# A change to a kernel

A Trainium2 kernel in Tile. Each change is traced through the code before it is run; then its result is given, and at the end why.

## The kernel

This version passes the check below. Parts that the changes do not touch are left out, as marked.

~~~python
from contextlib import ExitStack
import concourse.bass as bass
import concourse.tile as tile
from concourse import mybir
from concourse.masks import make_identity
from concourse._compat import with_exitstack
# ... lines 7 to 12 stand in the diff
LN_EPS = 1e-5
ATT_EPS = 1e-6
# ... lines 15 to 20 stand in the diff
    ctx: ExitStack,
    tc: tile.TileContext,
    x: bass.AP,
    wq: bass.AP,
    bq: bass.AP,
    wk: bass.AP,
    bk: bass.AP,
    wv: bass.AP,
    bv: bass.AP,
    gamma: bass.AP,
    w_gate: bass.AP,
    w_up: bass.AP,
    w_down: bass.AP,
    out: bass.AP,
):
    nc = tc.nc
    B, C, L = x.shape
    FF = w_gate.shape[0]
    P = 128
    T = 2
    GT = T * P
    NG = C // GT
    N = B * NG
    KC = L // P
    NB = FF // 64
    HF = T * FF
    NIC = HF // P
    CB = P // BLK
    NS = NIC + T * L // P
    I32 = mybir.dt.int32
    U16 = mybir.dt.uint16
    ctx.enter_context(tc.manual_schedule())
    const = ctx.enter_context(tc.tile_pool(name="const", bufs=1))
    small = ctx.enter_context(tc.tile_pool(name="small", bufs=3))
# ... lines 55 to 62 stand in the diff
    def group_of(t: bass.AP, n: int) -> bass.AP:
        b, g = divmod(n, NG)
        return t[b, g * GT : (g + 1) * GT, :].rearrange("(p t) d -> p t d", t=T)
# ... lines 66 to 84 stand in the diff
                w[p0 : p0 + 64, 0 : nb * L].rearrange("p (j k) -> p j k", k=L),
                part[rows, :].rearrange("(j p) k -> p j k", p=64),
            )
        wgu_n.append(w)
        load_x(len(wgu_n))
    wqk_n = const.tile([P, 2, KC, L], F32, tag="wqk_n", name="wqk_n")
    nc.sync.dma_start(wqk_n[:, 0], wq.rearrange("(t p) k -> p t k", p=P))
    nc.sync.dma_start(wqk_n[:, 1], wk.rearrange("(t p) k -> p t k", p=P))
    wv_sb = const.tile([P, KC, L + 2], F32, tag="wv", name="wv_sb")
# ... lines 94 to 98 left out
    bqk_col = const.tile([P, 2 * KC], F32, tag="bqk", name="bqk_col")
    nc.sync.dma_start(bqk_col[:, 0:KC], bq.rearrange("(c p) -> p c", p=P))
    nc.sync.dma_start(bqk_col[:, KC:], bk.rearrange("(c p) -> p c", p=P))
    nc.sync.dma_start(wv_sb[:, :, P], bv.rearrange("(c p) -> p c", p=P))
# ... lines 103 to 109 stand in the diff
    load_x(5)
    load_x(6)
    ident = const.tile([P, P], F32, tag="ident", name="ident")
# ... lines 113 to 119 stand in the diff
    nc.scalar.activation(small.tile([P, 1], F32, tag="warm", name="warm"), ident[:, 0:1], AF.Silu)
    def largest(sc: bass.AP, src: bass.AP):
        nc.vector.tensor_reduce(
            sc, src.rearrange("p a (n k) -> p a n k", k=BLK), AX.X, ALU.max, apply_absolute_value=True
        )
    def inverse(sc: bass.AP, nm: str, turned=None) -> bass.AP:
        n = sc.shape[1]
        tag = "invw" if turned is None else "inv"
        inv = small.tile([P, NS * CB], F32, tag=tag, name=f"inv_{nm}", bufs=2)[:, 0:n]
        nc.vector.tensor_scalar(sc, sc, 1.0 / 6.0, MIN_SCALE, ALU.mult, ALU.max)
        if turned is None:
            nc.vector.reciprocal(inv, sc)
# ... lines 132 to 199 stand in the diff
        r = small.tile(shape, F32, tag=f"isq_r{shape}", name=f"isq_r_{nm}")
        nc.vector.tensor_scalar(y.bitcast(I32), v.bitcast(I32), 1, None, ALU.logical_shift_right)
        nc.vector.tensor_scalar(
            y.bitcast(I32), y.bitcast(I32), -1.0, float(0x5F3759DF), ALU.mult, ALU.add
        )
        return y, r
    def inv_sqrt_steps(dst: bass.AP, v: bass.AP, y: bass.AP, r: bass.AP):
        for i in range(3):
            nc.gpsimd.tensor_tensor(r, y, y, ALU.mult)
            nc.gpsimd.tensor_tensor(r, r, v, ALU.mult)
            nc.gpsimd.tensor_scalar(r, r, -0.5, 1.5, ALU.mult, ALU.add)
            nc.gpsimd.tensor_tensor(y if i < 2 else dst, y, r, ALU.mult)
    stats, xnt, xqt, hs, gates = {}, {}, {}, {}, {}
    grams, whole, ready = {}, {}, {}
    def statistics(*ns: int):
        ns = [n for n in ns if n < N]
# ... lines 216 to 218 left out
        mv = small.tile([P, 3 * T, 2], F32, tag="mv", name=f"mv_{ns[0]}")[:, 0:K, :]
        st = small.tile([P, 3 * T, 6], F32, tag="bn", name=f"bn_{ns[0]}", bufs=2)[:, 0:K, :]
        for i, n in enumerate(ns):
# ... lines 222 to 225 left out
        ve = small.tile([P, 3 * T], F32, tag="ve", name=f"ve_{ns[0]}", bufs=2)[:, 0:K]
        nc.vector.tensor_scalar(ve, mv[:, :, 1], LN_EPS, None, ALU.add)
        return ns, mv, ve, inv_sqrt_first(ve, f"ln{ns[0]}")
    def deviations(state):
        if state is None:
            return
        ns, mv, ve, first = state
        K = T * len(ns)
        rstd = small.tile([P, 3 * T], F32, tag="rstd", name=f"rstd_{ns[0]}")[:, 0:K]
        shift = small.tile([P, 3 * T], F32, tag="shift", name=f"shift_{ns[0]}")[:, 0:K]
        nc.gpsimd.tensor_scalar(shift, mv[:, :, 0], -1.0, None, ALU.mult)
        inv_sqrt_steps(rstd, ve, *first)
        nc.gpsimd.tensor_tensor(shift, shift, rstd, ALU.mult)
        for i, n in enumerate(ns):
            part = slice(i * T, (i + 1) * T)
            stats[n] = rstd[:, part], shift[:, part]
    def normalize(n: int):
        if n >= N:
            return
        rstd, shift = stats.pop(n)
        for t in range(T):
            nc.scalar.activation(
# ... lines 248 to 250 left out
                scale=rstd[:, t : t + 1],
                bias=shift[:, t : t + 1],
            )
    def evict(dst: bass.AP, src: bass.AP):
        nc.scalar.copy(dst, src)
    def gram_step(n: int):
        if n >= N:
            return
        b, g = divmod(n, NG)
        if g == 0:
            grams[b] = ps_gr.tile([P, 512], F32, tag="gram", name=f"gram_{b}")
        xn = xns[n % len(xns)]
        for t in range(T):
            for c, o in ((0, 0), (1, L + 1)):
                nc.tensor.matmul(
# ... lines 266 to 269 left out
                    stop=(g == NG - 1 and t == T - 1),
                    skip_group_check=True,
                )
    def turn_xn(n: int):
        if n >= N:
            return
        xn = xns[n % len(xns)]
        tp = ps_tp.tile([P, 512], F32, tag="tp", name=f"tp_xn{n}")
        for c in range(KC):
# ... lines 279 to 300 stand in the diff
        scales[n] = small.tile([P, NS * CB], F32, tag="scs", name=f"scs_{n}", bufs=2)[:, 0 : ng * CB]
        sc = scales[n].rearrange("p (b g) -> p g b", b=CB)
        src = hs.pop(n).rearrange("p (t f) -> p t f", t=T)
        largest(sc[:, 0:NIC, :], src)
# ... lines 305 to 316 stand in the diff
        nc.tensor.transpose(tp[0:n, 0:P], sc, ident)
        st = small.tile([P, P], F32, tag="sct", name=f"sct_{key}", bufs=2)
# ... lines 319 to 325 stand in the diff
            .rearrange("(b g) t -> b (g t)", b=CB)
# ... lines 327 to 371 stand in the diff
            hs[n][:, o : o + nb * 64],
            si[:, :nb, :].rearrange("p j f -> p (j f)"),
# ... lines 374 to 398 stand in the diff
    def open_bank(pool, tag: str):
        od = pool.tile([P, 512], F32, tag=tag, name=f"zero_{tag}")
        nc.tensor.matmul(od, zero[:, 0:P], zero, start=True, stop=True)
        opened[tag] = od
    def keep_busy(count: int):
        for _ in range(count):
            nc.tensor.matmul(opened["at"], zero[:, 0:P], zero, start=True, stop=True)
    def preset(n: int, pool=ps_at, tag: str = "at"):
        m_b = whole[n // NG][1]
        ready[n] = pool.tile([P, T, L], F32, tag=tag, name=f"at_{n}")
        nc.scalar.copy(ready[n], m_b.unsqueeze(1).to_broadcast([P, T, L]))
    def attend(n: int):
        M = whole[n // NG][0]
        xt = xnt.pop(n)
        for t in range(T):
            for c in range(KC):
                nc.tensor.matmul(
                    ready[n][:, t, :],
                    xt[:, c, t * P : (t + 1) * P],
                    M[:, c, :],
                    start=False,
                    stop=(c == KC - 1),
                    skip_group_check=True,
                )
    def gated(n: int, od):
        nc.vector.tensor_tensor(gates[n], gates[n], od, ALU.mult)
    def finish(n: int, adder):
        if n < 0:
            return
        gate = gates.pop(n)
        adder.tensor_tensor(gate, gate, x_last.pop(n), ALU.add)
        to_store.append((n, gate))
    to_store = []
    def store():
        while to_store:
            n, gate = to_store.pop()
            nc.sync.dma_start(group_of(out, n), gate)
    def spread_rows(dst: bass.AP, t: bass.AP, nm: str):
        ps = ps_tp.tile([P, 512], F32, tag="tp", name=f"pb_{nm}")
        for c in range(KC):
            nc.tensor.transpose(
                ps[:, c * P : (c + 1) * P], t[:, c : c + 1].to_broadcast([P, P]), ident
            )
        evict(dst, ps[:, 0:L])
    def attention(b: int):
        gram = grams[b]
        S = alg.tile([P, KC, L + 1], F32, tag="S", name=f"S_{b}")
# ... lines 446 to 466 stand in the diff
                nc.tensor.matmul(
                    ps[:, 0 : L + 1],
                    wqkt[:, k, i * P : (i + 1) * P],
                    S[:, k, :],
                    start=(k == 0),
                    stop=(k == KC - 1),
# ... lines 473 to 480 stand in the diff
            nc.vector.scalar_tensor_tensor(
                prod,
# ... lines 483 to 485 left out
                ALU.mult,
                ALU.mult,
                accum_out=n2[:, i : i + 1],
            )
            nc.vector.tensor_copy(ru[:, i : i + 1], ps[:, L : L + 1])
            if s == 0:
# ... lines 492 to 509 stand in the diff
        yield
        ps = ps_tp.tile([P, KC, L], F32, tag="tp", name=f"pq_{b}")
# ... lines 512 to 517 left out
        evict(R, ps)
        yield
        yield
        r_b = alg.tile([P, L], F32, tag="row", name=f"rb_{b}", bufs=2)
        spread_rows(r_b, r[:, 0:KC], f"r{b}")
        ps = ps_od.tile([P, KC, L], F32, tag="od", name=f"pa_{b}")
        for c in range(KC):
            j = slice(L + c * P, L + (c + 1) * P)
            for k in range(KC):
                nc.tensor.matmul(
# ... lines 528 to 535 stand in the diff
            nc.vector.scalar_tensor_tensor(
                G1[:, c, :], r_b, bqk_col[:, i : i + 1], ps[:, c, :], ALU.mult, ALU.add
            )
# ... lines 539 to 544 stand in the diff
            for k in range(KC):
                nc.tensor.matmul(
                    ps[:, 0 : L + 2],
                    G1[:, k, t * P : (t + 1) * P],
                    wv_sb[:, k, :],
                    start=(k == 0),
# ... lines 551 to 559 stand in the diff
                tg[:, t : t + 1], r[:, t : t + 1], ATT_EPS, ps[:, L + 1 : L + 2], ALU.mult, ALU.add
            )
        nc.vector.reciprocal(tg, tg)
        nc.vector.tensor_scalar(tg, tg, gam, None, ALU.mult)
        MT = alg.tile([P, KC, L + 1], F32, tag="Q", name=f"MT_{b}")
        for t, ps in enumerate(pts):
            d = slice(t * (P + 1), t * (P + 1) + P)
            rest = slice(0, P + 1) if t else slice(P, L + 1)
            nc.vector.scalar_tensor_tensor(
                MT[:, t, d], ps[:, d], tg[:, t : t + 1], ident, ALU.mult, ALU.add
            )
            nc.vector.tensor_scalar(MT[:, t, rest], ps[:, rest], tg[:, t : t + 1], None, ALU.mult)
        yield
        ps = ps_tp.tile([P, KC, L], F32, tag="tp", name=f"pM_{b}")
# ... lines 574 to 577 left out
        M = alg.tile([P, KC, L], F32, tag="M", name=f"M_{b}", bufs=2)
        evict(M, ps)
# ... lines 580 to 589 stand in the diff
            tp = ps_tp.tile([P, 512], F32, tag="tp", name=f"tp_gu{j0}_{c}")
            for j in range(nb):
# ... lines 592 to 598 stand in the diff
        H = P // 2
        ends = small.tile([P, KC, P], F32, tag="ends", name="ends", bufs=1)
        w3 = wdz.rearrange("p (t f) -> p t f", t=KC)
        nc.scalar.copy(ends[:, :, 0:H], w3[:, :, FF - H : FF])
        nc.scalar.copy(ends[:, :, H:P], w3[:, :, 0:H])
        nc.gpsimd.memset(wdt[H:P, half, :], 0.0)
        nc.gpsimd.memset(wdt[0:H, half + 1, :], 0.0)
        for i in range(0, NIC - 1, 2):
            tp = ps_tp.tile([P, 512], F32, tag="tp", name=f"tp_d{i}")
            at = [i + k if i + k < half else i + k + 2 for k in range(2)]
            for k in range(2):
                f0 = at[k] * P if at[k] < half else (at[k] - half - 2) * P + H
                for t in range(KC):
                    nc.tensor.transpose(
                        tp[:, k * L + t * P : k * L + (t + 1) * P], w3[:, t, f0 : f0 + P], ident
                    )
            if at[1] == at[0] + 1:
                evict(wdt[:, at[0] : at[0] + 2, :].rearrange("p i n -> p (i n)"), tp)
            else:
                for k in range(2):
                    evict(wdt[:, at[k], :], tp[:, k * L : (k + 1) * L])
            yield
        tp = ps_tp.tile([P, 512], F32, tag="tp", name="tp_d")
        for t in range(KC):
            nc.tensor.transpose(tp[:, t * P : (t + 1) * P], ends[:, t, :], ident)
        evict(wdt[0:H, half, :], tp[0:H, 0:L])
        evict(wdt[H:P, half + 1, :], tp[H:P, 0:L])
        yield
    wqkt = const.tile([P, KC, 2 * L], F32, tag="wqkt", name="wqkt")
    def turn_qk():
        for c in range(KC):
            tp = ps_tp.tile([P, 512], F32, tag="tp", name=f"tp_qk{c}")
            for s in range(2):
                for t in range(KC):
                    o = s * L + t * P
                    nc.tensor.transpose(
                        tp[:, o : o + P], wqk_n[:, s, t, c * P : (c + 1) * P], ident
                    )
            evict(wqkt[:, c, :], tp)
# ... lines 638 to 655 stand in the diff
    wz = rounded(w0, tw)
    normalize(1)
    xz = rounded(s_x, tx)
    turn_gu(0, wz)
    turn_xq(0, xz)
# ... lines 661 to 670 stand in the diff
    keep_busy(5)
    turn_xq(1, rounded(s_x, tx))
    w2 = scale_gu(2, nc.gpsimd)
# ... lines 674 to 685 stand in the diff
    wz = rounded(w2, tw)
    normalize(3)
# ... lines 688 to 694 stand in the diff
    turn_xn(3)
# ... lines 696 to 824 stand in the diff
            moments = statistics(s + 5, s + 6)
# ... lines 826 to 879 stand in the diff
    'L0_attn_Wq',
    'L0_attn_bq',
# ... lines 882 to 891 left out
def kernel(**inputs):
# ... lines 893 to 899 left out
    for name in _INS:
        a = _np.ascontiguousarray(inputs[name])
        arrays[f"in_{name}_dram"] = a
        args.append(nc.dram_tensor(f"in_{name}_dram", a.shape, _mybir.dt.from_np(a.dtype), kind="ExternalInput").ap())
    for i, (shape, dtype) in enumerate(_OUTS):
        dt = _mybir.dt.from_np(_np.dtype(dtype))
        args.append(nc.dram_tensor(f"out_{i}_dram", shape, dt, kind="ExternalOutput").ap())
# ... lines 907 to 911 left out
~~~

## The check

Each version is built for the chip and then run in the instruction-level simulator with its race detector on. The run must end, and the outputs must be finite and agree with the reference within bounds. A version can fail by a data race, a semaphore race, a deadlock, NaN or inf, wrong values, a read of memory that it has not written, or a refusal by the build. The simulator fills memory that was never written with NaN and refuses most reads of bytes that still belong to an earlier tile. Tile gives a tile its slot at its first write; tiles of one tag take their slots in the order in which the code first writes them, while other ready work may be reordered; a deadlock over slots is found when the kernel is built.

## Change 1, to the kernel above

~~~diff
--- before.py
+++ after.py
@@ -7,6 +7,7 @@
 F32 = mybir.dt.float32
 BF16 = mybir.dt.bfloat16
 F16 = mybir.dt.float16
+F32R = mybir.dt.float32r
 AF = mybir.ActivationFunctionType
 ALU = mybir.AluOpType
 AX = mybir.AxisListType
@@ -15,6 +16,8 @@
 MIN_SCALE = 1e-12
 BLK = 16
 F16_EXPONENT = 0x7C00
+SHORT = 1.0 - 2.0**-13
+STEP = 2.0**12
 DOWN = 1.0 - 3 * 2.0**-24
 @with_exitstack
 def kernel_body(
@@ -55,8 +58,8 @@
     tok = ctx.enter_context(tc.tile_pool(name="tok", bufs=1))
     alg = ctx.enter_context(tc.tile_pool(name="alg", bufs=1))
     ps_tp = ctx.enter_context(tc.tile_pool(name="ps_tp", bufs=2, space=bass.MemoryType.PSUM))
-    ps_gu = ctx.enter_context(tc.tile_pool(name="ps_gu", bufs=2, space=bass.MemoryType.PSUM))
-    ps_od = ctx.enter_context(tc.tile_pool(name="ps_od", bufs=2, space=bass.MemoryType.PSUM))
+    ps_gu = ctx.enter_context(tc.tile_pool(name="ps_gu", bufs=3, space=bass.MemoryType.PSUM))
+    ps_od = ctx.enter_context(tc.tile_pool(name="ps_od", bufs=1, space=bass.MemoryType.PSUM))
     dram = ctx.enter_context(tc.tile_pool(name="dram", bufs=2, space=bass.MemoryType.DRAM))
     ps_at = ctx.enter_context(tc.tile_pool(name="ps_at", bufs=1, space=bass.MemoryType.PSUM))
     ps_gr = ctx.enter_context(tc.tile_pool(name="ps_gr", bufs=1, space=bass.MemoryType.PSUM))
@@ -66,19 +69,20 @@
     x_sb = {}
     def load_x(n: int):
         if n < N:
-            xt = tok.tile([P, T, L], F32, tag="x", name=f"x_{n}", bufs=6)
+            xt = tok.tile([P, T, L], F32, tag="x", name=f"x_{n}", bufs=5)
             nc.sync.dma_start(xt, group_of(x, n))
             x_sb[n] = xt
     x_last = {}
-    def reload_x(n: int):
+    def reload_x(n: int, tag: str = "xl"):
         if 0 <= n < N:
-            x_last[n] = tok.tile([P, T, L], F32, tag="xl", name=f"xl_{n}", bufs=3)
+            x_last[n] = tok.tile([P, T, L], F32, tag=tag, name=f"xl_{n}", bufs=2)
             nc.sync.dma_start(x_last[n], group_of(x, n))
     chunks = [(j0, min(4, NB - j0)) for j0 in range(0, NB, 4)]
     wgu_n = []
     load_x(0)
     for j0, nb in chunks:
-        w = tok.tile([P, HF], F32, tag="h", name=f"wgu_n{j0}", bufs=4)
+        tag, bufs = ("h", 3) if len(wgu_n) < 2 else ("hqt", 1)
+        w = tok.tile([P, HF], F32, tag=tag, name=f"wgu_n{j0}", bufs=bufs)
         rows = slice(j0 * 64, (j0 + nb) * 64)
         for p0, part, queue in ((0, w_gate, nc.sync if j0 else nc.scalar), (64, w_up, nc.sync)):
             queue.dma_start(
@@ -103,7 +107,7 @@
     gam = const.tile([P, 1], F32, tag="gam", name="gam")
     nc.sync.dma_start(gam, gamma.partition_broadcast(P))
     load_x(4)
-    wd_n = tok.tile([P, NS * P], F32, tag="se", name="wd_n", bufs=2)[:, 0:HF]
+    wd_n = tok.tile([P, NS * P], F32, tag="se", name="wd_n", bufs=1)[:, 0:HF]
     nc.sync.dma_start(
         wd_n.rearrange("p (t i) -> p t i", t=KC), w_down.rearrange("(t p) i -> p t i", p=P)
     )
@@ -113,7 +117,7 @@
     make_identity(nc, ident)
     nc.gpsimd.memset(wv_sb[:, :, L + 1 : L + 2], 1.0)
     xns = []
-    for i in range(5):
+    for i in range(4):
         xn = const.tile([P, T, L + 1], F32, tag=f"xn{i}", name=f"xn{i}")
         nc.gpsimd.memset(xn[:, :, L : L + 1], 1.0)
         xns.append(xn)
@@ -132,68 +136,59 @@
         else:
             nc.vector.reciprocal(inv.rearrange("p (g b) -> p g b", b=CB), turned)
         return inv
-    def over(src: bass.AP, inv: bass.AP, F: int, kind: str, nm: str, sc=None):
-        a = src.shape[1]
-        most = T * L if kind == "x" else HF
-        tag, bufs = {"x": ("yx", 2), "h": ("yh", 1), "w": ("hqt", 2)}[kind]
-        y = tok.tile([P, most], F32, tag=tag, name=f"y_{nm}", bufs=bufs)[:, 0:F]
+    def over(y: bass.AP, src: bass.AP, inv: bass.AP):
+        a, n = src.shape[1], inv.shape[1]
         nc.vector.scalar_tensor_tensor(
             y.rearrange("p (a n k) -> p a n k", a=a, k=BLK),
             src.rearrange("p a (n k) -> p a n k", k=BLK),
             DOWN,
-            inv.rearrange("p (a n) -> p a n", a=a).unsqueeze(3).to_broadcast([P, a, F // a // BLK, BLK]),
+            inv.rearrange("p (a n) -> p a n", a=a).unsqueeze(3).to_broadcast([P, a, n // a, BLK]),
             ALU.mult,
             ALU.mult,
         )
-        return sc, y, F, kind, nm
-    def scaled(src: bass.AP, F: int, kind: str, nm: str, multiplier=nc.vector):
-        n, a = F // BLK, src.shape[1]
-        most = T * L if kind == "x" else HF
-        sc = small.tile([P, most // BLK], F32, tag="scx" if kind == "x" else "sch", name=f"sc_{nm}")[:, 0:n]
+    def scaled(src: bass.AP, y: bass.AP, nm: str, multiplier=nc.vector):
+        a = src.shape[1]
+        n = y.shape[1] // BLK
+        sc = small.tile([P, NIC * CB], F32, tag="sch", name=f"sc_{nm}")[:, 0:n]
         largest(sc, src)
         inv = inverse(sc, nm)
         if multiplier is nc.vector:
-            return over(src, inv, F, kind, nm, sc)
-        nc.vector.tensor_scalar(inv, inv, DOWN, None, ALU.mult)
-        y = tok.tile([P, most], F32, tag="hqt", name=f"y_{nm}", bufs=2)[:, 0:F]
-        multiplier.tensor_tensor(
-            y.rearrange("p (a n k) -> p a n k", a=a, k=BLK),
-            src.rearrange("p a (n k) -> p a n k", k=BLK),
-            inv.rearrange("p (a n) -> p a n", a=a).unsqueeze(3).to_broadcast([P, a, n // a, BLK]),
-            ALU.mult,
-        )
-        return sc, y, F, kind, nm
-    def short(state):
-        sc, y, F, kind, nm = state
-        most = T * L if kind == "x" else HF
-        t = tok.tile([P, most], F16, tag="tx" if kind == "x" else "th", name=f"t_{nm}", bufs=2)[:, 0:F]
+            over(y, src, inv)
+        else:
+            nc.vector.tensor_scalar(inv, inv, DOWN, None, ALU.mult)
+            multiplier.tensor_tensor(
+                y.rearrange("p (a n k) -> p a n k", a=a, k=BLK),
+                src.rearrange("p a (n k) -> p a n k", k=BLK),
+                inv.rearrange("p (a n) -> p a n", a=a).unsqueeze(3).to_broadcast([P, a, n // a, BLK]),
+                ALU.mult,
+            )
+        return sc, y, nm
+    def short(y: bass.AP, nm: str):
+        return short_part(grid_tile(y, nm), y, 0, y.shape[1])
+    def grid_tile(y: bass.AP, nm: str):
+        return tok.tile([P, NS * P], F16, tag="t", name=f"t_{nm}", bufs=2)[:, 0 : y.shape[1]]
+    def short_part(t: bass.AP, y: bass.AP, lo: int, hi: int):
         upper = y.bitcast(BF16).rearrange("p (f two) -> p f two", two=2)[:, :, 1]
-        nc.scalar.activation(t, upper, AF.Copy, scale=1.0 + 2.0**-9)
+        nc.scalar.activation(t[:, lo:hi], upper[:, lo:hi], AF.Copy, scale=1.0 + 2.0**-9)
         return t
-    def on_grid(state, t):
-        sc, y, F, kind, nm = state
-        most = T * L if kind == "x" else HF
-        m = tok.tile([P, most], BF16, tag="mx" if kind == "x" else "mh", name=f"m_{nm}")[:, 0:F]
+    def on_grid(t: bass.AP, nm: str):
+        m = tok.tile([P, NS * P], BF16, tag="m", name=f"m_{nm}")[:, 0 : t.shape[1]]
         nc.vector.tensor_scalar(m.bitcast(U16), t.bitcast(U16), F16_EXPONENT, None, ALU.bitwise_and)
         nc.vector.tensor_scalar(m, m.bitcast(F16), 1.0, 96.0, ALU.max, ALU.mult)
         q = t.bitcast(BF16)
         nc.vector.tensor_tensor(q, m, t, ALU.add)
         nc.vector.tensor_tensor(q, q, m, ALU.subtract)
         return q
-    def rounded(state, t, multiplier=nc.vector) -> bass.AP:
-        return rescaled(state, on_grid(state, t), multiplier)
-    def rescaled(state, q, multiplier=nc.vector) -> bass.AP:
-        sc, y, F, kind, nm = state
-        multiplier.tensor_tensor(
+    def rounded(state, t) -> bass.AP:
+        sc, y, nm = state
+        q = on_grid(t, nm)
+        nc.vector.tensor_tensor(
             y.rearrange("p (n k) -> p n k", k=BLK),
             q.rearrange("p (n k) -> p n k", k=BLK),
-            sc.unsqueeze(2).to_broadcast([P, F // BLK, BLK]),
+            sc.unsqueeze(2).to_broadcast([P, sc.shape[1], BLK]),
             ALU.mult,
         )
         return y
-    def inv_sqrt(dst: bass.AP, v: bass.AP, nm: str):
-        first = inv_sqrt_first(v, nm)
-        inv_sqrt_steps(dst, v, *first)
     def inv_sqrt_first(v: bass.AP, nm: str):
         shape = list(v.shape)
         y = small.tile(shape, F32, tag=f"isq_y{shape}", name=f"isq_y_{nm}")
@@ -279,22 +274,21 @@
             for t in range(T):
                 o = c * GT + t * P
                 nc.tensor.transpose(tp[:, o : o + P], xn[:, t, c * P : (c + 1) * P], ident)
-        xt = tok.tile([P, KC, GT], F32, tag="xnt", name=f"xnt_{n}", bufs=11)
+        xt = tok.tile([P, KC, GT], F32, tag="xnt", name=f"xnt_{n}", bufs=10)
         evict(xt.rearrange("p c t -> p (c t)"), tp)
         xnt[n] = xt
     def tokens(n: int) -> bass.AP:
         return xns[n % len(xns)][:, :, 0:L]
     def scale_x(n: int):
-        return scaled(tokens(n), T * L, "x", f"x{n}")
-    def xqt_tile(n: int):
-        tag, bufs = ("gate", 7) if n < 4 else ("xqt", 2)
-        xqt[n] = tok.tile([P, T, KC, P], F32, tag=tag, name=f"xqt_{n}", bufs=bufs)
-        return xqt[n].rearrange("p t c k -> p (t c k)")
+        y = tok.tile([P, T * L], F32, tag="f", name=f"y_x{n}", bufs=2)
+        return scaled(tokens(n), y, f"x{n}")
+    HELD = 4
     def turn_xq(n: int, xq: bass.AP):
         tp = ps_tp.tile([P, 512], F32, tag="tp", name=f"tp_xq{n}")
         for o in range(0, T * L, P):
             nc.tensor.transpose(tp[:, o : o + P], xq[:, o : o + P], ident)
-        evict(xqt_tile(n), tp)
+        xqt[n] = tok.tile([P, T, KC, P], F32, tag=f"xq{n % 3}", name=f"xqt_{n}", bufs=2)
+        evict(xqt[n].rearrange("p t c k -> p (t c k)"), tp)
     scales, spread_sc, turned = {}, {}, {}
     def scale_h(n: int, m: int = N):
         ng = NS if m < N else NIC
@@ -305,12 +299,12 @@
         if m < N:
             largest(sc[:, NIC:, :], tokens(m))
         inv = inverse(scales[n], f"h{n}", sc)
-        inv_x[n] = inv[:, NIC * CB :]
-        return over(src, inv[:, 0 : NIC * CB], HF, "h", f"h{n}")
-    inv_x = {}
-    def scale_x_of(n: int, h: int):
-        return over(tokens(n), inv_x.pop(h), T * L, "x", f"x{n}")
-    def turn_scales(key):
+        y = tok.tile([P, NS * P], F32, tag="y", name=f"y_h{n}", bufs=1)[:, 0 : ng * P]
+        over(y[:, 0:HF], src, inv[:, 0 : NIC * CB])
+        if m < N:
+            over(y[:, HF:], tokens(m), inv[:, NIC * CB :])
+        return y
+    def turn_scales(key, tag: str = "se"):
         sc = scales.pop(key)
         n = sc.shape[1]
         tp = ps_tp.tile([P, 512], F32, tag="tp", name=f"tp_sc{key}")
@@ -319,7 +313,8 @@
         evict(st[0:n, :], tp[0:n, 0:P])
         there = dram.tile([NS * CB, P], F32, tag="there", name=f"there_{key}")
         nc.sync.dma_start(there[0:n, :], st[0:n, :])
-        se = tok.tile([P, NS * P], F32, tag="se", name=f"se_{key}", bufs=2)[:, 0 : n * BLK]
+        most = NS * P if tag == "se" else HF
+        se = tok.tile([P, most], F32, tag=tag, name=f"se_{key}", bufs=1 if tag == "se" else 3)[:, 0 : n * BLK]
         nc.sync.dma_start(
             se,
             there[0:n, :]
@@ -327,45 +322,75 @@
             .unsqueeze(1)
             .to_broadcast([CB, BLK, n * BLK]),
         )
-        se = se.rearrange("p (g t) -> p g t", t=P)
         spread_sc[key] = se
-    def turn_q(kind: str, n: int, q: bass.AP):
+    def turn_q(n: int, q: bass.AP, tag: str = "qt"):
         F = q.shape[1]
-        qt = tok.tile([P, F // P, P], BF16, tag=f"qt{kind}", name=f"qt_{kind}{n}", bufs=2 if kind == "h" else 1)
-        nc.sync.dma_start_transpose(qt, q)
-        turned[kind, n] = qt
+        most = NS if tag == "qt" else NIC
+        qt = tok.tile([P, most, P], BF16, tag=tag, name=f"qt_{n}", bufs=1 if tag == "qt" else 3)
+        nc.sync.dma_start_transpose(qt[:, 0 : F // P, :], q)
+        turned[n] = qt.rearrange("p g t -> p (g t)")
     def rescale_x(n: int, key: int):
-        nc.vector.tensor_tensor(
-            xqt_tile(n),
-            turned.pop(("x", n)).rearrange("p g t -> p (g t)"),
-            spread_sc[key][:, NIC:, :].rearrange("p g t -> p (g t)"),
-            ALU.mult,
-        )
-    def rescale_h(n: int):
-        ht = tok.tile([P, HF], F32, tag="hqt", name=f"hqt_{n}", bufs=2)
-        hqt[n] = ht.rearrange("p (g t) -> p g t", t=P)
-        nc.vector.tensor_tensor(
-            ht,
-            turned.pop(("h", n)).rearrange("p g t -> p (g t)"),
-            spread_sc[n][:, 0:NIC, :].rearrange("p g t -> p (g t)"),
-            ALU.mult,
-        )
-    def gate_up(n: int, t: int, j0: int, nb: int):
+        f = tok.tile([P, T * L], F32, tag="f", name=f"f_{n}", bufs=2)
+        nc.gpsimd.tensor_tensor(f, turned[key][:, HF:], spread_sc[key][:, HF:], ALU.mult)
+        return f
+    def part(n: int, i: int):
+        return tok.tile([P, T * L], F32R, tag=f"xq{i}", name=f"xq{i}_{n}", bufs=2)
+    def part_a(n: int, f: bass.AP):
+        a = part(n, 0)
+        nc.scalar.activation(a, f, AF.Copy, scale=SHORT)
+        xqt[n] = [a]
+    def part_b(n: int, f: bass.AP):
+        b = part(n, 1)
+        nc.gpsimd.tensor_tensor(b, f, xqt[n][0].bitcast(F32), ALU.subtract)
+        xqt[n].append(b)
+    def part_m(n: int):
+        a, b = xqt[n]
+        m = part(n, 2)
+        nc.vector.scalar_tensor_tensor(m, b.bitcast(F32), -STEP, a.bitcast(F32), ALU.mult, ALU.add)
+        xqt[n] = [z.rearrange("p (t c k) -> p t c k", t=T, c=KC) for z in (a, b, m)]
+    def rescale_h(n: int, lo: int = 0, hi: int = HF):
+        if lo == 0:
+            ht = tok.tile([P, HF], F32, tag="hqt", name=f"hqt_{n}", bufs=1)
+            hqt[n] = ht.rearrange("p (g t) -> p g t", t=P)
+        ht = hqt[n].rearrange("p g t -> p (g t)")
+        nc.vector.tensor_tensor(ht[:, lo:hi], turned[n][:, lo:hi], spread_sc[n][:, lo:hi], ALU.mult)
+        if hi == HF:
+            turned.pop(n), spread_sc.pop(n)
+    def gu_begin(n: int, t: int, i: int):
+        j0, nb = chunks[i]
         if n not in hs:
-            hs[n] = tok.tile([P, HF], F32, tag="h", name=f"h_{n}", bufs=4)
-        gu = ps_gu.tile([P, 512], F32, tag="gu", name=f"gu_{n}_{t}_{j0}")
-        for c in range(KC):
+            hs[n] = tok.tile([P, HF], F32, tag="h", name=f"h_{n}", bufs=3)
+        gu = ps_gu.tile([P, 512], F32, tag="gu", name=f"gu_{n}_{t}_{i}")
+        if n <= HELD:
+            pairs = [(xqt[n][:, t, c, :], wp[i, c][:, 0 : nb * P]) for c in range(KC)]
+        else:
+            cols = slice(j0 * P, (j0 + nb) * P)
+            pairs = [(xqt[n][k][:, t, c, :], wgu[k][:, c, cols]) for k in range(2) for c in range(KC)]
+        for k, (x_k, w_k) in enumerate(pairs):
             nc.tensor.matmul(
-                gu[:, : nb * P],
-                xqt[n][:, t, c, :],
-                wgu[:, c, j0 * P : (j0 + nb) * P],
-                start=(c == 0),
-                stop=(c == KC - 1),
-            )
+                gu[:, : nb * P], x_k, w_k, start=(k == 0), stop=(k == len(pairs) - 1), skip_group_check=True
+            )
+        if n > HELD:
+            nc.scalar.activation(gu[:, : nb * P], gu[:, : nb * P], AF.Copy, scale=1.0 + 1.0 / STEP)
+        return n, t, i, gu
+    def gu_end(state):
+        n, t, i, gu = state
+        j0, nb = chunks[i]
+        if n > HELD:
+            cols = slice(j0 * P, (j0 + nb) * P)
+            for c in range(KC):
+                nc.tensor.matmul(
+                    gu[:, : nb * P],
+                    xqt[n][2][:, t, c, :],
+                    wgu[2][:, c, cols],
+                    start=False,
+                    stop=(c == KC - 1),
+                    skip_group_check=True,
+                )
         pair = gu[:, : nb * P].rearrange("p (j s f) -> p j s f", s=2, f=64)
-        si = tok.tile([P, 4, 64], F32, tag="si", name=f"si_{n}_{t}_{j0}", bufs=3)
+        si = tok.tile([P, 4, 64], F32, tag="si", name=f"si_{n}_{t}_{i}", bufs=3)
         nc.scalar.activation(si[:, :nb, :], pair[:, :, 0, :], AF.Silu)
-        up = tok.tile([P, 4, 64], F32, tag="up", name=f"up_{n}_{t}_{j0}", bufs=3)
+        up = tok.tile([P, 4, 64], F32, tag="up", name=f"up_{n}_{t}_{i}", bufs=3)
         nc.scalar.copy(up[:, :nb, :], pair[:, :, 1, :])
         o = t * FF + j0 * 64
         nc.gpsimd.tensor_tensor(
@@ -374,25 +399,27 @@
             up[:, :nb, :].rearrange("p j f -> p (j f)"),
             ALU.mult,
         )
-    hqt = {}
-    def down(n: int):
-        od = ps_od.tile([P, T, L], F32, tag="od", name=f"dn_{n}")
+    def gate_up(n: int, t: int, i: int):
+        gu_end(gu_begin(n, t, i))
+    hqt, ods = {}, {}
+    def down(n: int, part: int, parts: int = 2, banks=None):
         half = NIC // T
-        for t in range(T):
-            for i in range(half + 1):
-                nc.tensor.matmul(
-                    od[:, t, :],
-                    hqt[n][:, t * half + i, :],
-                    wdt[:, t * (half + 1) + i, :],
-                    start=(i == 0),
-                    stop=(i == half),
-                )
+        t, i = divmod(part, parts)
+        if n not in ods:
+            ods[n] = ps_od.tile([P, T, L], F32, tag="od", name=f"dn_{n}")
+        size = (half + 1) // parts
+        for i in range(i * size, (i + 1) * size):
+            nc.tensor.matmul(
+                ods[n][:, t, :],
+                hqt[n][:, t * half + i, :],
+                wdt[:, t * (half + 1) + i, :],
+                start=(i == 0),
+                stop=(i == half),
+            )
+    def gate_of(n: int):
+        gates[n] = tok.tile([P, T, L], F32, tag="gate", name=f"gate_{n}", bufs=6)
+        nc.scalar.activation(gates[n], ods.pop(n), AF.Silu)
         hqt.pop(n)
-        return od
-    def gate_of(n: int, od):
-        gate = tok.tile([P, T, L], F32, tag="gate", name=f"gate_{n}", bufs=7)
-        nc.scalar.activation(gate, od, AF.Silu)
-        gates[n] = gate
     zero = alg.tile([P, 512], BF16, tag="zero", name="zero")
     nc.gpsimd.memset(zero, 0.0)
     opened = {}
@@ -446,21 +473,19 @@
         evict(S[:, 0, :], gram[:, 0 : L + 1])
         evict(S[:, 1, P : L + 1], gram[:, L + 1 : L + 2 + P])
         yield
-        yield
-        yield
         ps = ps_tp.tile([P, 512], F32, tag="tp", name=f"pS_{b}")
         nc.tensor.transpose(ps[:, 0:P], S[:, 0, P:L], ident)
         evict(S[:, 1, 0:P], ps[:, 0:P])
         u_b = alg.tile([P, L], F32, tag="row", name=f"ub_{b}", bufs=2)
         spread_rows(u_b, S[:, :, L], f"u{b}")
+        yield
         n2 = small.tile([P, 2 * KC], F32, tag="n2", name=f"n2_{b}", bufs=1)
         ru = small.tile([P, 2 * KC], F32, tag="ru", name=f"ru_{b}", bufs=1)
         Q = alg.tile([P, KC, L], F32, tag="Q", name=f"Q_{b}")
         yield
-        yield
         xs = []
         for i, (pool, tag) in enumerate(
-            ((ps_od, "od"), (ps_tp, "tp"), (ps_tp, "tp"), (ps_od, "od"))
+            ((ps_tp, "tp"), (ps_tp, "tp"), (ps_gu, "gu"), (ps_od, "od"))
         ):
             ps = pool.tile([P, 512], F32, tag=tag, name=f"px_{b}_{i}")
             for k in range(KC):
@@ -473,8 +498,6 @@
                 )
             xs.append(ps)
         yield
-        yield
-        yield
         for i, ps in enumerate(xs):
             s, t = divmod(i, KC)
             prod = alg.tile([P, L], F32, tag="prod", name=f"prod_{b}_{i}")
@@ -492,18 +515,17 @@
                 nc.vector.scalar_tensor_tensor(
                     Q[:, t, :], u_b, bqk_col[:, i : i + 1], ps[:, 0:L], ALU.mult, ALU.add
                 )
-        yield
         r = small.tile([P, 2 * KC], F32, tag="r", name=f"r_{b}", bufs=1)
         nc.vector.tensor_tensor(r, ru, nb_col, ALU.add)
         nc.vector.tensor_tensor(ru, ru, r, ALU.add)
         nc.vector.tensor_tensor(ru, ru, bqk_col, ALU.mult)
         nc.vector.tensor_tensor(n2, n2, ru, ALU.add)
         inv = small.tile([P, 2 * KC], F32, tag="invn", name=f"inv_{b}", bufs=1)
-        inv_sqrt(inv, n2, f"n{b}")
+        first = inv_sqrt_first(n2, f"n{b}")
+        yield
+        yield
+        inv_sqrt_steps(inv, n2, *first)
         nc.gpsimd.tensor_tensor(r, r, inv, ALU.mult)
-        yield
-        yield
-        yield
         yield
         for t in range(KC):
             nc.vector.tensor_scalar(Q[:, t, :], Q[:, t, :], inv[:, t : t + 1], None, ALU.mult)
@@ -528,8 +550,6 @@
                     ps[:, c, :], wqkt[:, k, j], R[:, k, :], start=(k == 0), stop=(k == KC - 1)
                 )
         yield
-        yield
-        yield
         G1 = alg.tile([P, KC, L], F32, tag="G1", name=f"G1_{b}")
         for c in range(KC):
             i = KC + c
@@ -539,6 +559,7 @@
             nc.vector.tensor_scalar(
                 G1[:, c, :], G1[:, c, :], inv[:, i : i + 1], 1.0, ALU.mult, ALU.add
             )
+        yield
         pts = []
         for t in range(KC):
             ps = ps_tp.tile([P, 512], F32, tag="tp", name=f"pm_{b}_{t}")
@@ -551,9 +572,6 @@
                     stop=(k == KC - 1),
                 )
             pts.append(ps)
-        yield
-        yield
-        yield
         tg = small.tile([P, KC], F32, tag="tg", name=f"tg_{b}", bufs=1)
         for t, ps in enumerate(pts):
             nc.vector.scalar_tensor_tensor(
@@ -580,10 +598,11 @@
         m_b = alg.tile([P, L], F32, tag="mrow", name=f"mb_{b}", bufs=2)
         spread_rows(m_b, MT[:, :, P], f"m{b}")
         whole[b] = M, m_b
-    wgu = const.tile([P, KC, NB * P], F32, tag="wgu", name="wgu")
+    wgu = [const.tile([P, KC, NB * P], F32R, tag=f"wgu{i}", name=f"wgu{i}") for i in range(3)]
+    wp = {}
     def scale_gu(i: int, multiplier):
-        nb = chunks[i][1]
-        return scaled(wgu_n[i][:, 0 : nb * L].unsqueeze(1), nb * L, "w", f"gu{i}", multiplier)
+        y = wgu_n[i][:, 0 : chunks[i][1] * L]
+        return scaled(y.unsqueeze(1), y, f"gu{i}", multiplier)
     def turn_gu(i: int, wz):
         j0, nb = chunks[i]
         for c in range(KC):
@@ -592,7 +611,28 @@
                 nc.tensor.transpose(
                     tp[:, j * P : (j + 1) * P], wz[:, j * L + c * P : j * L + (c + 1) * P], ident
                 )
-            evict(wgu[:, c, j0 * P : (j0 + nb) * P], tp[:, : nb * P])
+            wp[i, c] = tok.tile([P, 512], F32, tag="gate", name=f"wp_{i}_{c}", bufs=6)
+            evict(wp[i, c][:, : nb * P], tp[:, : nb * P])
+    def split_gu(i: int, tag: str = "y"):
+        j0, nb = chunks[i]
+        cols = slice(j0 * P, (j0 + nb) * P)
+        if tag == "y":
+            rest = tok.tile([P, NS * P], F32, tag=tag, name=f"rest_{i}", bufs=1)
+            rest = [rest[:, c * 512 : c * 512 + nb * P] for c in range(KC)]
+        else:
+            rest = [tok.tile([P, T * L], F32, tag=tag, name=f"rest_{i}_{c}", bufs=2)[:, 0 : nb * P] for c in range(KC)]
+        c_, d_, m_ = ([w[:, c, cols] for c in range(KC)] for w in wgu)
+        for c in range(KC):
+            nc.scalar.activation(c_[c], wp[i, c][:, 0 : nb * P], AF.Copy, scale=SHORT)
+            nc.gpsimd.tensor_tensor(rest[c], wp[i, c][:, 0 : nb * P], c_[c].bitcast(F32), ALU.subtract)
+        yield
+        for c in range(KC):
+            nc.scalar.activation(d_[c], rest[c], AF.Copy, scale=STEP)
+            nc.gpsimd.tensor_tensor(rest[c], d_[c].bitcast(F32), c_[c].bitcast(F32), ALU.subtract)
+        yield
+        for c in range(KC):
+            nc.scalar.activation(m_[c], rest[c], AF.Copy, scale=1.0 / STEP)
+        yield
     wdt = const.tile([P, NIC + 1, L], F32, tag="wdt", name="wdt")
     def turn_d(wdz):
         half = NIC // T
@@ -638,18 +678,20 @@
     nb_col = const.tile([P, 2 * KC], F32, tag="nb", name="nb_col")
     def spread_biases():
         nc.gpsimd.tensor_scalar(nb_col, bqk_col, float(C), None, ALU.mult)
+    def short_of(state):
+        return short(state[1], state[2])
     def pieces(n: int, i: int):
         for t in range(T):
-            gate_up(n, t, *chunks[i])
+            gate_up(n, t, i)
     open_bank(ps_at, "at")
     deviations(statistics(0))
     w0 = scale_gu(0, nc.vector)
     normalize(0)
-    tw = short(w0)
+    tw = short_of(w0)
     moments = statistics(1)
     s_x = scale_x(0)
     deviations(moments)
-    tx = short(s_x)
+    tx = short_of(s_x)
     gram_step(0)
     turn_xn(0)
     keep_busy(9)
@@ -661,10 +703,10 @@
     w1 = scale_gu(1, nc.gpsimd)
     s_x = scale_x(1)
     moments = statistics(2)
-    gate_up(0, 0, *chunks[0])
-    tx = short(s_x)
-    tw = short(w1)
-    gate_up(0, 1, *chunks[0])
+    gate_up(0, 0, 0)
+    tx = short_of(s_x)
+    tw = short_of(w1)
+    gate_up(0, 1, 0)
     deviations(moments)
     gram_step(1)
     turn_xn(1)
@@ -674,12 +716,12 @@
     pieces(1, 0)
     wz = rounded(w1, tw)
     normalize(2)
-    tw = short(w2)
+    tw = short_of(w2)
     turn_gu(1, wz)
     moments = statistics(3)
     s_x = scale_x(2)
     deviations(moments)
-    tx = short(s_x)
+    tx = short_of(s_x)
     gram_step(2)
     turn_xn(2)
     pieces(0, 1)
@@ -688,7 +730,7 @@
     pieces(1, 1)
     turn_xq(2, rounded(s_x, tx))
     s_x = scale_x(3)
-    tx = short(s_x)
+    tx = short_of(s_x)
     moments = statistics(4, 5, 6)
     pieces(2, 0)
     gram_step(3)
@@ -696,129 +738,132 @@
     xz = rounded(s_x, tx)
     deviations(moments)
     turn_gu(2, wz)
-    wd = scaled(wd_n.unsqueeze(1), HF, "w", "d")
+    wd = scaled(wd_n.unsqueeze(1), wd_n, "d")
     pieces(2, 1)
     normalize(4)
     pieces(0, 2)
-    td = short(wd)
+    td = short_of(wd)
     turn_xq(3, xz)
     s_x = scale_x(4)
-    tx = short(s_x)
+    tx = short_of(s_x)
+    parts = split_gu(0)
+    next(parts)
     pieces(1, 2)
+    next(parts)
     wdz = rounded(wd, td)
     turn_qk()
     wd_turns = turn_d(wdz)
     pieces(2, 2)
+    next(parts)
     load_x(7)
     load_x(8)
-    h_state = scale_h(0)
+    parts = split_gu(1)
+    next(parts)
+    y_h = scale_h(0)
     normalize(5)
-    gate_up(3, 0, *chunks[0])
+    gate_up(3, 0, 0)
     next(wd_turns)
-    gate_up(3, 1, *chunks[0])
-    th = short(h_state)
+    next(wd_turns)
+    gate_up(3, 1, 0)
+    th = short(y_h, "h0")
+    next(wd_turns)
     next(wd_turns)
     gram_step(4)
     turn_xn(4)
+    next(parts)
+    for _ in wd_turns:
+        pass
     turn_scales(0)
     turn_xq(4, rounded(s_x, tx))
-    turn_q("h", 0, on_grid(h_state, th))
-    gate_up(3, 0, *chunks[1])
-    next(wd_turns)
-    gate_up(3, 1, *chunks[1])
-    next(wd_turns)
-    h_state = 1, scale_h(1, 5)
-    th = short(h_state[1])
+    turn_q(0, on_grid(th, "h0"))
+    gate_up(3, 0, 1)
+    gate_up(3, 1, 1)
+    y_h = scale_h(1, 5)
+    th = short(y_h, "h1")
     spread_biases()
-    gate_up(3, 0, *chunks[2])
-    next(wd_turns)
-    gate_up(3, 1, *chunks[2])
-    next(wd_turns)
+    gate_up(3, 0, 2)
+    next(parts)
+    gate_up(3, 1, 2)
     gram_step(5)
-    s_x = scale_x_of(5, 1)
-    tx = short(s_x)
     turn_xn(5)
     turn_scales(1)
-    turn_q("h", 1, on_grid(h_state[1], th))
-    turn_q("x", 5, on_grid(s_x, tx))
+    rescale_h(0)
+    turn_q(1, on_grid(th, "h1"))
     load_x(9)
-    rescale_h(0)
     normalize(6)
     moments = statistics(7, 8)
     att = None
     def turn():
         if att:
             next(att, None)
-    def close(f: int, adder):
-        if f in ready:
-            gated(f, ready.pop(f))
-            finish(f, adder)
+    def close(f: int):
+        gated(f, ready.pop(f))
+        finish(f, nc.gpsimd)
     for s in range(3, N - 1):
         load_x(s + 7)
-        reload_x(s - 7)
+        reload_x(s - 6)
+        f = s - 7
         more_x = s + 3 < N
-        now = [s - 1] if s < N - 3 else [s - 1, s] if s == N - 3 else [s]
-        before = [s - 2] if s < N - 2 else [s - 2, s - 1]
-        work = []
-        def take(h: int):
-            work.append((h, scale_h(h, s + 3)))
-        pieces(s + 1, 0)
+        pairs = [(s + 1, t, i) for i in range(len(chunks)) for t in range(T)]
+        turn()
+        u0 = gu_begin(*pairs[0])
+        if f >= 0:
+            preset(f)
+        xs = rescale_x(s + 2, s - 2) if 4 < s + 2 < N else None
+        if s == 3:
+            parts = split_gu(2, "f")
+            next(parts)
         gram_step(s + 3)
-        pieces(s + 1, 1)
         if more_x and (s + 3) % NG == NG - 1:
             att = attention((s + 3) // NG)
         turn()
-        take(now[0])
-        if s == 3:
-            pieces(s + 1, 2)
-            for _ in wd_turns:
-                pass
-        if s < N - 2:
-            ths = [short(h_state) for h, h_state in work]
-        if s > 3:
-            pieces(s + 1, 2)
+        y_h = scale_h(s - 1, s + 3)
+        th = grid_tile(y_h, f"h{s - 1}")
+        u1 = gu_begin(*pairs[1])
+        gu_end(u0)
+        if xs is not None:
+            part_a(s + 2, xs)
         if s % 2:
             deviations(moments)
+        u2 = gu_begin(*pairs[2])
+        gu_end(u1)
+        if xs is not None:
+            part_b(s + 2, xs)
+        if s == 3:
+            next(parts)
+            for q in range(2 * T):
+                down(0, q)
+            gate_of(0)
+        if f >= 0:
+            attend(f)
+        turn_xn(s + 3)
+        short_part(th, y_h, 0, FF)
+        u3 = gu_begin(*pairs[3])
+        gu_end(u2)
+        short_part(th, y_h, FF, HF)
         turn()
-        close(s - 8, nc.gpsimd)
-        for h in now[1:]:
-            take(h)
-            ths.append(short(work[-1][1]))
+        rescale_h(s - 2)
         if more_x:
-            s_x = scale_x_of(s + 3, now[0])
-            tx = short(s_x)
-        if 4 < s + 2 < N:
-            rescale_x(s + 2, s - 2)
-        if s == N - 3:
-            rescale_h(before.pop())
-        if s % NG < NG - 1:
-            turn_xn(s + 3)
+            short_part(th, y_h, HF, NS * P)
+        if xs is not None:
+            part_m(s + 2)
+        if f >= 0:
+            close(f)
+        u4 = gu_begin(*pairs[4])
+        gu_end(u3)
+        turn_scales(s - 1)
+        down(s - 2, 0)
+        u5 = gu_begin(*pairs[5])
+        gu_end(u4)
+        down(s - 2, 1)
+        turn_q(s - 1, on_grid(th, f"h{s - 1}"))
         turn()
-        if s >= 7:
-            preset(s - 7)
-        od = down(s - 3)
-        for h in now:
-            turn_scales(h)
-        if s % NG == NG - 1:
-            turn_xn(s + 3)
-        turn()
-        gate_of(s - 3, od)
-        if s >= 7:
-            attend(s - 7)
-        turn()
-        if s == N - 2:
-            ths = [short(h_state) for h, h_state in work]
-            turn()
-            rescale_h(before[0])
-        for (h, h_state), th in zip(work, ths):
-            turn_q("h", h, on_grid(h_state, th))
-        if s < N - 2:
-            turn()
-        if more_x:
-            turn_q("x", s + 3, on_grid(s_x, tx))
-        if s < N - 2:
-            for h in before:
-                rescale_h(h)
+        gu_end(u5)
+        if s == 3:
+            next(parts)
+        down(s - 2, 2)
+        down(s - 2, 3)
+        gate_of(s - 2)
         store()
         normalize(s + 4)
         if s % 2 == 0:
@@ -826,54 +871,62 @@
         turn()
     n = N - 1
     f = n - 7
-    turn()
-    turn()
-    od = down(n - 3)
-    while next(att, att) is not att:
+    for _ in att:
         pass
-    gate_of(n - 3, od)
-    rescale_h(n - 2)
-    close(f - 1, nc.gpsimd)
-    h_state = scale_h(n)
-    store()
-    banks = (ps_at, "at"), (ps_gr, "gram"), (ps_gu, "gu"), (ps_gu, "gu")
+    y_h = scale_h(n - 1)
+    th = short(y_h, f"h{n - 1}")
+    turn_scales(n - 1, "h")
+    banks = (ps_at, "at"), (ps_gr, "gram"), (ps_gu, "gu"), (ps_gu, "gu"), (ps_gu, "gu")
     for bank in banks[1:]:
         open_bank(*bank)
-    reload_x(f)
     reload_x(f + 1)
-    for i in range(f + 2, N):
+    reload_x(f + 2, "f")
+    for i in range(f + 3, N):
         x_last[i] = x_sb[i]
-    for i in range(3):
+    for i in range(5):
         preset(f + i, *banks[i])
-    th = short(h_state)
-    preset(f + 3, *banks[3])
-    od = down(n - 2)
+    for i in range(5):
+        attend(f + i)
+    close(f)
+    close(f + 1)
+    store()
+    turn_q(n - 1, on_grid(th, f"h{n - 1}"), "h")
+    rescale_h(n - 2)
+    y_h = scale_h(n)
+    th = short(y_h, f"h{n}")
+    preset(f + 5, *banks[0])
     turn_scales(n)
-    gate_of(n - 2, od)
-    turn_q("h", n, on_grid(h_state, th))
+    for q in range(2 * T):
+        down(n - 2, q)
+    gate_of(n - 2)
+    close(f + 2)
+    store()
+    turn_q(n, on_grid(th, f"h{n}"))
+    close(f + 3)
+    close(f + 4)
+    store()
     rescale_h(n - 1)
-    for i in range(4):
-        attend(f + i)
-        close(f + i, nc.gpsimd)
-        store()
-        preset(f + i + 4, *banks[i])
-    od = down(n - 1)
-    rescale_h(n)
-    gate_of(n - 1, od)
-    for i in (4, 5):
-        attend(f + i)
-        close(f + i, nc.gpsimd)
+    preset(f + 6, *banks[1])
+    preset(f + 7, *banks[2])
+    attend(f + 5)
+    for q in range(2 * T):
+        down(n - 1, q)
+    gate_of(n - 1)
+    close(f + 5)
     store()
-    od = down(n)
-    gate_of(n, od)
-    attend(n - 1)
-    close(n - 1, nc.gpsimd)
+    attend(f + 6)
+    attend(f + 7)
+    rescale_h(n, 0, (NIC // T + 1) * P)
+    rescale_h(n, (NIC // T + 1) * P)
+    close(f + 6)
     store()
-    attend(n)
-    at, gate, x_n = ready.pop(n), gates.pop(n), x_last.pop(n)
+    gate = tok.tile([P, T, L], F32, tag="gate", name=f"gate_{n}", bufs=6)
     for t in range(T):
-        nc.vector.tensor_tensor(gate[:, t, :], gate[:, t, :], at[:, t, :], ALU.mult)
-        nc.vector.tensor_tensor(gate[:, t, :], gate[:, t, :], x_n[:, t, :], ALU.add)
+        for q in range(2):
+            down(n, t * 2 + q)
+        nc.scalar.activation(gate[:, t, :], ods[n][:, t, :], AF.Silu)
+        nc.vector.tensor_tensor(gate[:, t, :], gate[:, t, :], ready[n][:, t, :], ALU.mult)
+        nc.vector.tensor_tensor(gate[:, t, :], gate[:, t, :], x_last[n][:, t, :], ALU.add)
         nc.sync.dma_start(group_of(out, n)[:, t, :], gate[:, t, :])
 _INS = [
     'L0_attn_x',
~~~

### Trace

1. The diff in order.
- F32R, SHORT and STEP are added.
- PSUM: ps_gu goes 2 to 3 banks, ps_od 2 to 1.
- SBUF tags: x 6 to 5; xl 3 to 2; h 4 to 3; wgu_n chunk 2 moves to "hqt" (1 slot); wd_n "se" 2 to 1; xns 5 to 4.
- `over`/`scaled`/`short`/`rounded` now work on a given `y`, in place for the weights. New shared tags are "y" (1 slot), "f" (2), "t" (2) and "m".
- xqt moves to tags xq0..xq2, two slots each.
- `gate_up` splits into `gu_begin`/`gu_end`. For n > HELD = 4 it uses three float32r products and rescales PSUM in place.
- `down` is cut into parts; "gate" has 6 slots and first holds `wp`.
- `split_gu` is a generator with three phases; its `rest` is on "y" or "f".
- The attention yields are thinned, and the prologue, main loop and tail are reordered.

2. Sizes. The loops over `KC`, the 512-column banks and L + 1 columns fit L = 256, so KC = 2. `turn_d` keeps 64-row ends, so NIC is odd. Three chunks are indexed, so NB = NIC is 9 or 11, and half + 1 is 5 or 6. `size = (half + 1) // parts` must lose nothing, which holds for 11: size 3, parts 0..2 and 3..5. FF's value is not printed, so 11 (FF = 704) is the consistent reading.

3. PSUM total: 2 + 3 + 1 + 1 + 1 = 8 banks, the eight that exist.

4. Does the float32r product give the same value? Take x = a + b and w = c + e. Then d = STEP·e, the third weight is e − c/STEP, and the third x is a − STEP·b. The sum (ac + STEP·be)(1 + 1/STEP) + (a − STEP·b)(e − c/STEP) expands to ac + be + ae + bc, which is (a+b)(c+e). The algebra closes.

5. Does the in-place ScalarE rescale of `gu` survive `start=False`? The Trainium skill's PSUM page states that ScalarE writes neither set nor clear the written bits, and that a later matmul adds where the bit is set. The first products set those columns with `start=(k == 0)`, and the bank belongs to one `gu` tile. The accumulation adds onto the rescaled data.

6. ps_od with one bank. `dn_{s-2}` is open from `down(s - 2, 0)` to `gate_of(s - 2)`, with one `turn()` inside. Attention is created before the trip's second turn. Turns 2, 3 and 4 run the S, u and n2 segments, and turn 5, after `gate_of`, writes the "od" px tile. The next trip's first turn reads it, before the next `down`. `pa` is written at a second turn and read at the third, again ahead of `down`. No overlap in TensorE order.

7. "gate": six `wp` tiles fill six slots. `gate_of(0)` at s = 3 needs wp[0,0], last read by u1 = (4,1,0), which is issued earlier. gate_6 at s = 8 takes gate_0's slot, closed and stored at s = 7. Fine.

8. "x": 5 slots, with load_x(0..6) written early. x_5 waits on the sync queue for x_0's readers on VectorE and ScalarE. Those readers do not wait for x_5, so the DMA only stalls. The version before already wrote 7 tiles into 6 slots like this, so a wait on a reader later in the code is harmless when no cycle closes.

9. "se": wd_n is drained by `for _ in wd_turns: pass` before `turn_scales(0)` writes se_0. se_1 waits on the sync queue for `rescale_h(0)`, whose `turn_q(0)` is issued earlier than se_1. No cycle.

10. "y", one slot. split_gu(0): all three `next(parts)` are done before `parts = split_gu(1)`. Then:
- `parts = split_gu(1)` / `next(parts)` writes `rest_1` on "y" (GpSimd).
- `y_h = scale_h(0)` writes `y_h0`, also on "y" with `bufs=1`, through VectorE `over`.
- The second `next(parts)`, after `turn_xn(4)`, reads and rewrites `rest_1`.
- The third, after `gate_up(3, 0, 2)`, reads it last: `nc.scalar.activation(m_[c], rest[c], ...)`.

11. Is `rest_1` free before `y_h0` needs the slot? No: its last reader is two phases later. VectorE's `over(y_h0)` must wait for ScalarE's phase 3. On ScalarE, `th = short(y_h, "h0")` stands before phases 2 and 3 and reads `y_h0`. Under code order per engine, which `tc.manual_schedule()` suggests, ScalarE waits for VectorE and VectorE for ScalarE.

12. A second path of the same cycle. "h" has 3 slots, holding h_0, h_1, h_2. `gate_up(3, 0, 0)` writes h_3 on GpSimd and needs h_0 released, whose last reader is `over(y_h0)`. GpSimd's phase 2 subtract of `rest_1` stands behind that write. So GpSimd is stuck too.

13. Could reordering open it? Phases 2 and 3 have no data dependence on `y_h0`; a scheduler free to move them ahead would free the slot. The body enters `manual_schedule`, and its interleaving (`keep_busy`, `next(parts)` placed by hand) relies on written order. The builder's exact freedom there is not printed, so some doubt remains.

14. The same question for "f" (2 slots) at s = 3. `xs = rescale_x(5, 1)` writes f_5. Then `split_gu(2, "f")` writes rest_2_0 and rest_2_1: three live tiles. rest_2_1's GpSimd write needs f_5 (or rest_2_0) released. f_5's last reader is `part_b`, a GpSimd instruction later in the code, and rest_2_0 is also used in later phases. In queue order GpSimd waits for itself, a second independent deadlock.

15. xq tags: xq0 holds n = 0 and 3, and xq0_5 takes slot 0 after `pieces(0, 2)`. xq1 and xq2 behave likewise. No fault.

16. Weighing. Arithmetic, banks, gates and od close. The slot cycle on "y" between `rest_1` and `y_h0` is met first in the code, does not depend on timing if engine order is the written order, and is repeated on "f" at s = 3. A slot cycle is found when the kernel is built. The forecast is a deadlock, with the reservation of step 13.

Verdict before the run: it deadlocks (chance of passing: 27 in 100).

### Result

The version deadlocked.

~~~text
DeadlockException: Deadlock detected!
Tile y_h0_745 (needed by I-746, InstTensorScalarPtr from kernel.py::141) is waiting for a slot of tag 'y' of pool 'tok' (bufs=1); all of that tag's slots are held by rest_1_735.
Tile h_3_749 (needed by I-757, InstTensorTensor from kernel.py::396) is waiting for a slot of tag 'h' of pool 'tok' (bufs=3); all of that tag's slots are held by h_0_306, h_1_379, h_2_550.
Tile tp_xn4_802 (needed by I-803, InstMatmult from kernel.py::276) is waiting for a slot of tag 'tp' of pool 'ps_tp' (bufs=2); all of that tag's slots are held by tp_d4_785, tp_d6_792.
If the tiles on a line above must be live at the same time, raise bufs= for their tag or give some of them another tag.
  line 960, in kernel: with _tile.TileContext(nc) as tc:
~~~

## Trying a fix

Steps 10 to 12 found it: y_h0 waits for rest_1 in the single 'y' slot; h_3 behind h_0, h_1, h_2 and tp_xn4 behind tp_d4, tp_d6 follow from that. Step 14 names the same slip on 'f'. Both splits must finish before their slots are wanted.

~~~diff
--- before.py
+++ after.py
@@ -758,6 +758,6 @@
     load_x(7)
     load_x(8)
-    parts = split_gu(1)
-    next(parts)
+    for _ in split_gu(1):
+        pass
     y_h = scale_h(0)
     normalize(5)
@@ -771,5 +771,4 @@
     gram_step(4)
     turn_xn(4)
-    next(parts)
     for _ in wd_turns:
         pass
@@ -783,5 +782,4 @@
     spread_biases()
     gate_up(3, 0, 2)
-    next(parts)
     gate_up(3, 1, 2)
     gram_step(5)
@@ -810,8 +808,8 @@
         if f >= 0:
             preset(f)
+        if s == 3:
+            for _ in split_gu(2, "f"):
+                pass
         xs = rescale_x(s + 2, s - 2) if 4 < s + 2 < N else None
-        if s == 3:
-            parts = split_gu(2, "f")
-            next(parts)
         gram_step(s + 3)
         if more_x and (s + 3) % NG == NG - 1:
@@ -831,5 +829,4 @@
             part_b(s + 2, xs)
         if s == 3:
-            next(parts)
             for q in range(2 * T):
                 down(0, q)
@@ -860,6 +857,4 @@
         turn()
         gu_end(u5)
-        if s == 3:
-            next(parts)
         down(s - 2, 2)
         down(s - 2, 3)
~~~

Every reader of rest_1 now precedes y_h0, and every reader of rest_2_0 and rest_2_1 precedes f_5, so neither slot wait points at later work. No tile, bank or byte is added, and all three weight parts are complete before token group 5 uses them. The remaining risk is a fault the deadlock hid, such as the written bits of the three reopened 'gu' banks in the tail, or the float32r bounds; the slot order of the other tags recounts cleanly. Chance of passing: 77 in 100.

The patched version passed the check.

The run confirms that the build orders every instruction and the values agree; the patched version was not run on a chip. The patch cures the fault but gives up the hand-placed overlap of `split_gu(1)` and `split_gu(2, "f")`. The hunks on "f" were not tested alone. "Both splits must finish before their slots are wanted" is too strong: phases 2 and 3 of `split_gu(1)` may also be written after `scale_h(0)`, so long as they stand before `gate_up(3, 0, 0)` and `short(y_h, "h0")`, since the wait of `y_h0` can then end.

## Why change 1 failed

The message shows the wait: a tile waits for a slot until the tile holding it is released, which is after its last use. Such a wait is harmless if that use can still run, and fatal if that use waits in turn, directly or through the queues of other engines, for the waiter. Here `y_h0` waits for the last use of `rest_1`, which stands on ScalarE behind `short(y_h, "h0")`, a reader of `y_h0`. Before the change there was no `split_gu`, and `scale_h` had its `y` on the tag "yh", which no generator used.

On a chip. The build stops while the instructions are being ordered, so no program exists and nothing reaches a chip.

The trace in hindsight. Steps 10 to 12 decided it and hold. The message adds `tp_xn4`, which the trace did not name: it waits because the evictions of its two holders stand behind `short(y_h, "h0")` on ScalarE.

The doubt of step 13 is settled: the builder did not move phases 2 and 3 ahead. Step 2 chose 11 from unprinted shapes, and the deadlock does not rest on it.

Step 14's second cycle on "f" was not reached, so no run shows it. It follows from the code, since `part_b` is a later GpSimd read of `f_5`. The patched version does not have it: `split_gu(2, "f")` is drained before `rescale_x` writes `f_5`.

To carry over. When a change puts the scratch of a generator that is advanced in phases on a tag with few slots, take each other tile of that tag that is first written before the last phase. Where the engines keep the written order, as under `tc.manual_schedule()`, either it finds a free slot, or one whose holder's last use can still run without the remaining phases, or nothing that the remaining phases need, on any engine, may stand behind the write of that tile or behind its readers.
